# A change to a kernel

A Trainium2 kernel in raw Bass. Each change is traced through the code before it is run; then its result is given, and at the end why.

## The inputs

From the reference program:

~~~python
kernel_name = 'mk_adaln_ffn_d1_seqx_r4_5651e8'
_drawn_inputs = setup_inputs
def setup_inputs(seed: int=0):
    np.random.seed(seed)
    _w = jnp.asarray
    def _rec_inputs():
        import jax
        import jax.numpy as jnp
        _rk = jax.random.key(seed)
        x = 7.22e-05 + 1 * jax.random.normal(jax.random.fold_in(_rk, 1), (8, 512, 256), jnp.float32)
        _lenS = 512 - jax.random.randint(jax.random.fold_in(_rk, 7), (8,), 0, max(1, 512 // 4) + 1, jnp.int32)
        _lenS2 = 512 - jax.random.randint(jax.random.fold_in(_rk, 8), (8,), 0, max(1, 512 // 4) + 1, jnp.int32)
        cond_2048 = 0.997298 + 0.498944 * jax.random.normal(jax.random.fold_in(_rk, 11), (8, 512), jnp.float32)
        return (x, cond_2048)
    x, cond_2048 = _rec_inputs()
    def _L0_cond_setup():
        import jax, jax.numpy as jnp
        import numpy as np
        EPS_IN = 1e-05
        EPS_DM = 1e-08
        def _dcoef(weight, style):
            return jax.lax.rsqrt(jnp.einsum('oi,bi->bo', jnp.square(weight), jnp.square(style)) + EPS_DM)
        key = jax.random.key(seed)
        ks = jax.random.split(key, 7)
        B, S, H = (8, 256, 256)
        lim = 1.0 / np.sqrt(H)
        u = lambda k, shp: jax.random.uniform(k, shp, jnp.float32, -lim, lim)
        return {'x': jax.random.normal(ks[0], (B, S, H), jnp.float32), 'q_weight': u(ks[1], (H, H)), 'k_weight': u(ks[2], (H, H)), 'v_weight': u(ks[3], (H, H)), 'w_weight': u(ks[4], (H, H)), 'u_weight': u(ks[5], (H, H)), 'styles': jax.random.normal(ks[6], (B, 2 * H), jnp.float32) * 0.5 + 1.0, 'num_heads': 16}
    _L0_cond_all = _L0_cond_setup()
    _L0_cond_in = {k: v for k, v in _L0_cond_all.items() if k in ('q_weight', 'k_weight', 'v_weight', 'w_weight', 'u_weight')}
    del _L0_cond_all
    def _L0_ffn_setup():
        import jax, jax.numpy as jnp
        import numpy as np
        INT8_MAX = 127.0
        def _absmax_scale(x, axes):
            amax = jnp.max(jnp.abs(x), axis=axes, keepdims=True)
            return jnp.maximum(amax, 1e-12) / INT8_MAX
        key = jax.random.key(seed)
        k1, k2 = jax.random.split(key)
        lhs = jax.random.normal(k1, (4, 2048, 256), dtype=jnp.float32)
        rhs = jax.random.normal(k2, (256, 256), dtype=jnp.float32)
        return {'lhs': lhs, 'rhs': rhs}
    _L0_ffn_all = _L0_ffn_setup()
    _L0_ffn_in = {k: v for k, v in _L0_ffn_all.items() if k in ('rhs',)}
    del _L0_ffn_all
    return {'x': x, 'cond_2048': cond_2048, 'L0_cond_q_weight': _L0_cond_in['q_weight'], 'L0_cond_k_weight': _L0_cond_in['k_weight'], 'L0_cond_v_weight': _L0_cond_in['v_weight'], 'L0_cond_w_weight': _L0_cond_in['w_weight'], 'L0_cond_u_weight': _L0_cond_in['u_weight'], 'L0_ffn_rhs': _L0_ffn_in['rhs']}
def setup_inputs(seed=0):
    import zlib
    import numpy as np
    out = dict(_drawn_inputs(seed))
    spreads = {}
    factors = {}
    for name, (base, spread) in spreads.items():
        noise = np.random.default_rng([zlib.crc32(name.encode()), seed]).standard_normal(out[name].shape)
        drawn = base * np.exp(spread * noise) if base else spread * noise
        out[name] = jnp.asarray(drawn.astype(out[name].dtype))
    for name, factor in factors.items():
        out[name] = (out[name] * factor).astype(out[name].dtype)
    return out
~~~

## The kernel

This version passes the check below. Parts that the changes do not touch are left out, as marked.

~~~python
from contextlib import ExitStack
import concourse.bass as bass
from concourse import mybir
F32 = mybir.dt.float32
F32R = mybir.dt.float32r
BF16 = mybir.dt.bfloat16
I32 = mybir.dt.int32
ALU = mybir.AluOpType
ACT = mybir.ActivationFunctionType
AX = mybir.AxisListType
P = 128
INT8_MAX = 127.0
MAGIC = 1.5 * 2.0 ** 23
EPS_NORM, EPS_DEMOD, EPS_AMAX = 1e-5, 1e-8, 1e-12
# ... lines 15 to 22 left out
def step_fills(t, last):
# ... lines 24 to 42 left out
    ffn = [[("ffn", y, n)] if y >= 0 else [] for n in range(2)]
# ... lines 44 to 51 left out
def adaln_ffn_kernel(nc, x, cond, wq, wk, wv, ww, wu, rhs, out):
    B, S, H = x.shape
    NH, D = 16, H // 16
    KT = S // P
    HC = H // P
# ... lines 57 to 64 left out
    DV = 32
# ... lines 66 to 69 left out
    NW = 3
# ... lines 71 to 73 left out
    ORDER = [("cond", 0, 0), ("sums", 0, 0), ("xt", 0, 0), ("xt", 0, 1), ("sums", 0, 1), ("norms", 0, 0), ("fold", 0, 0),
# ... lines 75 to 81 left out
    USE = {key: n for n, key in enumerate(ORDER)}
# ... lines 83 to 86 left out
    with ctx:
        def sb(name, shape, dt=F32):
            return ctx.enter_context(nc.sbuf_tensor(name, shape, dt))
        def sem(name):
            return ctx.enter_context(nc.semaphore(name))
        ident = sb("ident", [P, P])
        ones = sb("ones", [P, P])
# ... lines 94 to 128 left out
        w_demod = sb("w_demod", [P, 2, HC, H])
# ... lines 130 to 137 left out
        o_raw = sb("o_raw", [P, S])
        den = sb("den", [P, S])
        den_t = sb("den_t", [P, S])
        inv_den = sb("inv_den", [P, S // DV, 2])
        inv_t = den_t
        HALF_S = S // 2
        o_n = sb("o_n", [P, 2, S])
# ... lines 145 to 148 left out
        y_q = sb("y_q", [P, KT, H])
        x_res = sb("x_res", [P, KT, H])
        res = sb("res", [P, KT, H])
        amax = sb("amax", [P, KT])
        y_scale = sb("y_scale", [P, 2, KT])
        y_inv = sb("y_inv", [P, KT])
        demod_rows = o_n[:, :, :].rearrange("p k h -> p (k h)")[0:B, 0:3 * H].rearrange(
            "b (m o) -> b m o", m=3)
        y_qt = sb("y_qt", [P, HC, S], BF16)
        y_int = sb("y_int", [P, KT, H], BF16)
        ident_b = sb("ident_b", [P, P], BF16)
# ... lines 160 to 165 left out
        scores = ctx.enter_context(nc.psum_tensor("scores", [P, 4, S], F32))
        o_acc = ctx.enter_context(nc.psum_tensor("o_acc", [P, S], F32))
        work = ctx.enter_context(nc.psum_tensor("work", [P, NW, S], F32))
        def first_bank(m):
            return scores[:, m, :] if m < 4 else o_acc[:, :]
        w_loaded = [sem(f"w_loaded{m}") for m in range(5)]
        rhs_loaded, cond_loaded = sem("rhs_loaded"), sem("cond_loaded")
        first_x = [sem(f"first_x{i}") for i in range(2)]
        rows_stored, rows_loaded, style_loaded = sem("rows_stored"), sem("rows_loaded"), sem("style_loaded")
        x_loaded, res_loaded, pool_stored = sem("x_loaded"), sem("res_loaded"), sem("pool_stored")
        stack_loaded = [sem(f"stack_loaded{g}") for g in range(HC)]
        shift_loaded = sem("shift_loaded")
        zero_loaded = [sem(f"zero_loaded{par}") for par in range(2)]
        pool_setup, const_ready = sem("pool_setup"), sem("const_ready")
        k_cleared = sem("k_cleared")
        q_cleared = [sem(f"q_cleared{par}") for par in range(2)]
        demod_summed, root_ready, demod_ready = sem("demod_summed"), sem("root_ready"), sem("demod_ready")
        weight_ready, w_sq_ready, rhs_ready = sem("weight_ready"), sem("w_sq_ready"), sem("rhs_ready")
        first_rows = sem("first_rows")
        cond_ready, split_hi, split_done = sem("cond_ready"), sem("split_hi"), sem("split_done")
        first_ready, first_hi, wu_ready, ww_ready = sem("first_ready"), sem("first_hi"), sem("wu_ready"), sem("ww_ready")
        cols_ready, demod_rows_ready = sem("cols_ready"), sem("demod_rows_ready")
        work_ready, work_freed = sem("work_ready"), sem("work_freed")
        wvs_ready, wd_ready = sem("wvs_ready"), sem("wd_ready")
        var_ready, rstd_ready, xn_ready, xt_ready = sem("var_ready"), sem("rstd_ready"), sem("xn_ready"), sem("xt_ready")
        hi_ready, low_ready, zero_stored = sem("hi_ready"), sem("low_ready"), sem("zero_stored")
        squares_ready, norms_summed, norms_ready = sem("squares_ready"), sem("norms_summed"), sem("norms_ready")
        flag_ready, fold_ready, v_ready = sem("flag_ready"), sem("fold_ready"), sem("v_ready")
        m_ready, m_freed = sem("m_ready"), sem("m_freed")
        shift_ready, last_stored = sem("shift_ready"), sem("last_stored")
        inverse_ready, demod_step = sem("inverse_ready"), sem("demod_step")
        st_ready, exp_done, pv_done, o_saved = sem("st_ready"), sem("exp_done"), sem("pv_done"), sem("o_saved")
        den_ready = sem("den_ready")
        o_normed, yq_ready, yqt_ready = sem("o_normed"), sem("yq_ready"), sem("yqt_ready")
# ... lines 200 to 205 stand in the diff
        block = ctx.enter_context(nc.Block())
        @block.sync
        def _(sp):
            def load_x(a):
                sp.dma_start(x_sb[:, :, :], x[a].rearrange("(k p) h -> p k h", p=P)).then_inc(x_loaded, 16)
                sp.dma_start(rows[:, 0, :], cond[a, 0:H].partition_broadcast(P)).then_inc(style_loaded, 16)
            def load_rows(a):
                sp.dma_start(rows[:, 1:4, :], rows_dram[a].partition_broadcast(P)).then_inc(rows_loaded, 16)
            def load_residual(z):
                sp.dma_start(x_res[:, :, :], x[z].rearrange("(k p) h -> p k h", p=P)).then_inc(res_loaded, 16)
            def wait(semaphore, value):
                sp.wait_ge(semaphore, value)
                sp.sem_inc(spare, 1)
            def zero_shift(par):
                for e in range(2):
                    sp.dma_start(q_stack[e * HALF + BIAS:e * HALF + ROWS, par, :, :].bitcast(F32), zero_dram[:, :, :]
# ... lines 222 to 233 left out
            def load_shift(a):
                wait(flag_ready, a + 1)
                small = sp.value_load(flag[0:1, 0:1], min_val=0, max_val=1)
                with sp.If(small == 1):
                    sp.sem_inc(shift_loaded, SHIFT)
# ... lines 239 to 249 left out
            sp.dma_start(x_sb[:, 0:2, :], first[:, 0:2, :]).then_inc(first_x[0], 16)
            sp.dma_start(rows[:, 0, :], cond[0, 0:H].partition_broadcast(P)).then_inc(style_loaded, 16)
            sp.dma_start(x_sb[:, 2:4, :], first[:, 2:4, :]).then_inc(first_x[1], 16)
            sp.wait_ge(w_loaded[WK], 16)
            sp.wait_ge(first_x[0], 16)
            for m, w in ((WV, wv), (WW, ww), (WU, wu)):
                sp.dma_start(w_nat[m], w.rearrange("(c p) i -> p c i", p=P)).then_inc(w_loaded[m], 16)
            sp.dma_start(rhs_nat, rhs.rearrange("(c p) o -> p c o", p=P)).then_inc(rhs_loaded, 16)
            sp.wait_ge(xt_ready, 2)
            load_x(1)
            sp.wait_ge(q_cleared[0], 1)
            load_stack(0, 0, 0)
            load_stack(0, 0, 1)
            sp.wait_ge(k_cleared, 1)
# ... lines 264 to 268 left out
            sp.wait_ge(demod_rows_ready, 1)
            sp.dma_start(rows_dram[:, :, :], demod_rows[:, :, :]).then_inc(rows_stored, 16)
            sp.wait_ge(q_cleared[1], 1)
            sp.wait_ge(k_cleared, 2)
            sp.wait_ge(zero_stored, 16)
            for t in range(B):
# ... lines 275 to 278 left out
                if y >= 0:
                    wait(res_added, 2 * y)
                    load_residual(y)
                if a < B:
                    if t == 0:
                        wait(rows_stored, 16)
                    wait(v_ready, a * KT)
                    wait(wd_ready, a)
                    load_rows(a)
                    if a + 1 < B:
                        wait(work_ready, USE[("xt", a, 1)] + 1)
                        load_x(a + 1)
                    for n in range(4):
                        for part in range(2):
                            load_stack(a, n, part)
                    load_shift(a)
            for z in (B - 2, B - 1):
# ... lines 296 to 304 stand in the diff
            sp.wait_ge(last_stored, 32)
            sp.wait_ge(pool_stored, 16 * (B - 1))
        @block.gpsimd
        def _(pool):
            nc.gpsimd.memset(ident[:, :], 0.0).then_inc(pool_setup, 1)
            pool.wait_ge(pool_setup, 1)
            nc.gpsimd.affine_select(out=ident[:, :], in_=ident[:, :], compare_op=ALU.not_equal, fill=1.0, base=0,
                                    pattern=[[-1, P]], channel_multiplier=1).then_inc(const_ready, 1)
            nc.gpsimd.memset(half[:, :], -0.5).then_inc(pool_setup, 1)
            nc.gpsimd.memset(ones[:, :], 1.0).then_inc(const_ready, 1)
            nc.gpsimd.memset(zero_rows, 0.0).then_inc(pool_setup, 1)
            pool.wait_ge(const_ready, 1)
            nc.gpsimd.tensor_copy(ident_b[:, :], ident[:, :]).then_inc(unit_ready, 1)
# ... lines 318 to 329 left out
            def demodulation():
# ... lines 331 to 335 left out
                nc.gpsimd.tensor_tensor(square, root, root, ALU.mult).then_inc(demod_step, 1)
                pool.wait_ge(demod_step, 1)
                nc.gpsimd.tensor_tensor(square, square, demod_sum[:, some, :], ALU.mult).then_inc(demod_step, 1)
                pool.wait_ge(demod_step, 2)
                nc.gpsimd.tensor_scalar(square, square, -0.5, 1.5, ALU.mult, ALU.add).then_inc(demod_step, 1)
                pool.wait_ge(demod_step, 3)
                nc.gpsimd.tensor_tensor(root, root, square, ALU.mult).then_inc(demod_step, 1)
                pool.wait_ge(demod_step, 4)
                nc.gpsimd.tensor_tensor(v_demod, v_demod, cond_t[:, HC:2 * HC, :], ALU.mult).then_inc(demod_ready, 1)
# ... lines 345 to 347 left out
            def scale_values(a):
                for c in range(HC):
                    last = nc.gpsimd.tensor_scalar(wv_scaled[:, c, :], wv_nat[:, c, :], cols[:, a, 2 + c:3 + c],
                                                   None, ALU.mult)
                last.then_inc(wvs_ready, 1)
            def demodulate_output(b):
# ... lines 354 to 356 left out
                    pool.wait_ge(rows_loaded, b * 16)
                for c in range(HC):
                    last = nc.gpsimd.tensor_tensor(w_demod[:, b % 2, c, :], ww_t[:, c, :], rows[:, 2, :], ALU.mult)
                last.then_inc(wd_ready, 1)
            def square(a, n):
                pool.wait_ge(hi_ready, a * 4 + (n + 1))
                nc.gpsimd.tensor_tensor(squares[:, n, :], parts[:, n, 0, :], parts[:, n, 0, :], ALU.mult
# ... lines 364 to 371 stand in the diff
            def store(z):
                pool.wait_ge(res_added, z * 2 + 2)
                pool.sem_inc(spare, 1)
                nc.gpsimd.dma_start(out[z].rearrange("(k p) h -> p k h", p=P), res[:, :, :]).then_inc(pool_stored, 16)
            inverse_root(0)
            square(0, 0)
# ... lines 378 to 385 left out
            for t in range(B):
                a, y = t + 1, t - 2
                if y >= 0:
                    pool.wait_ge(work_ready, USE[("y", y, 1)] + 1)
# ... lines 390 to 405 left out
        def _(act):
# ... lines 407 to 415 left out
            def rounded(m, dst, done):
                nc.scalar.activation(dst, first_bank(m).rearrange("p (c o) -> p c o", c=HC), ACT.Copy).then_inc(done, 1)
            def roots(chunks, done):
                act.wait_ge(demod_summed, done)
                nc.scalar.activation(demod[:, chunks, :], demod_sum[:, chunks, :], ACT.Sqrt).then_inc(root_ready, 1)
            def first_features(c):
                use = USE[("xt", 0, c)]
                act.wait_ge(work_ready, use + 1)
                nc.scalar.activation(x_t[:, 0, c, :], work[:, use % NW, :], ACT.Copy).then_inc(first_hi, 1)
# ... lines 425 to 437 left out
            def high_part(a, n):
# ... lines 439 to 443 left out
                else:
                    use = USE[("k" if n % 2 else "q", a, n // 2)]
                    bank = work[:, use % NW, :]
                    act.wait_ge(work_ready, use + 1)
                    act.wait_ge(stack_loaded[n // 2], a * STACK)
                scale = cols[:, a, n // 2:n // 2 + 1] if n % 2 == 0 else 1.0
                nc.scalar.activation(parts[:, n, 0, :], bank, ACT.Copy, scale=scale).then_inc(hi_ready, 1)
# ... lines 451 to 455 left out
            def exponentials(r):
                for u in (2 * r, 2 * r + 1):
                    act.wait_ge(st_ready, u + 1)
                    if u % 2 == 0 and r >= RING:
                        act.wait_ge(pv_done, r - RING + 1)
                    pair = 2 * (u % 2)
                    nc.scalar.activation(probs[:, r % RING, pair:pair + 2, :], scores[:, pair:pair + 2, :],
                                         ACT.Exp).then_inc(exp_done, 1)
            def save_first(pair):
                act.wait_ge(pv_done, KT * (2 * pair + 1))
                if pair > 0:
                    act.wait_ge(o_normed, pair)
                nc.scalar.activation(o_raw[:, :], o_acc[:, :], ACT.Copy, scale=in_half[:, 0:1])
                nc.scalar.activation(den[:, :], o_acc[:, :], ACT.Copy, scale=in_half[:, 1:2]).then_inc(o_saved, 1)
# ... lines 470 to 485 left out
            act.wait_ge(work_ready, use + 1)
# ... lines 487 to 491 left out
            for t in range(B):
                a = t + 1
                for i in range(SUPER):
                    exponentials(t * ROUNDS + 2 * i)
                    if i in (2, 6):
                        save_first(2 * t + i // 4)
                    exponentials(t * ROUNDS + 2 * i + 1)
                    if a < B:
                        if i == 3:
                            high_part(a, 0)
                            high_part(a, 1)
# ... lines 503 to 513 stand in the diff
            def link(instruction):
                instruction.then_inc(dve_step, 1)
                chain.count += 1
                dve.wait_ge(dve_step, chain.count)
            def ready(*key):
                use = USE[key]
                assert use == taken.count, key
                taken.count += 1
                dve.wait_ge(work_ready, use + 1)
                return work[:, use % NW, :]
            def split(hi, lo, value):
                link(nc.vector.tensor_copy(hi, value))
                link(nc.vector.tensor_tensor(lo, value, hi, ALU.subtract))
# ... lines 527 to 531 left out
            def measure():
# ... lines 533 to 539 left out
                nc.vector.tensor_scalar(var_eps[:, :], mv[:, :, 1], EPS_NORM, None, ALU.add).then_inc(var_ready, 1)
# ... lines 541 to 546 left out
            def features(a, c):
                split(x_t[:, 0, c, :], x_t[:, 1, c, :], ready("xt", a, c))
                dve.sem_inc(work_freed, 1)
                dve.sem_inc(xt_ready, 1)
            def low_part(a, n):
# ... lines 552 to 561 left out
                if a > 0:
                    dve.wait_ge(low_ready, a * 4 + (n + 1))
                    dve.sem_inc(work_freed, 1)
            def skip_matrix(a):
                bank = ready("fold", a, 0).rearrange("p (c o) -> p c o", c=HC)
                split(vs_w[:, 0, :, H:2 * H], vs_w[:, 1, :, H:2 * H], bank)
                dve.sem_inc(work_freed, 1)
                dve.sem_inc(fold_ready, 1)
            def v_and_skip(b, k):
# ... lines 571 to 581 left out
                dve.wait_ge(v_ready, b * KT + (k + 1))
                dve.sem_inc(work_freed, 1)
# ... lines 584 to 587 left out
            def bound_flag(a):
                link(nc.vector.tensor_copy(norm_row[:, :], ready("norms", a, 0)[0:1, 0:P]))
                dve.sem_inc(work_freed, 1)
# ... lines 591 to 599 left out
            def row_shift(a):
# ... lines 601 to 605 left out
                with dve.Else():
                    for k in range(KT):
                        for h in range(NH):
                            n = k * NH + h
                            dve.wait_ge(m_ready, a * M_USES + (n + 1))
                            nc.vector.reduce_max(row_max[:, k, h:h + 1], work[:, n % NW, :], AX.X).then_inc(m_freed, 1)
# ... lines 612 to 620 left out
            def add_second(pair):
                dve.wait_ge(pv_done, KT * (2 * pair + 2))
                dve.wait_ge(o_saved, 2 * pair + 1)
                nc.vector.scalar_tensor_tensor(den[:, :], o_acc[:, :], in_half[:, 0:1], den[:, :], ALU.mult, ALU.add
                                               ).then_inc(den_ready, 1)
                nc.vector.scalar_tensor_tensor(o_raw[:, :], o_acc[:, :], in_half[:, 1:2], o_raw[:, :], ALU.mult, ALU.add
                                               ).then_inc(o_saved, 1)
            def invert(pair):
                dve.wait_ge(den_ready, pair + 1)
                link(nc.vector.transpose(den_t[:, :], den[:, :]))
                by_half = den_t[:, :].rearrange("p (b e d) -> p b e d", e=2, d=D)
                for e in range(2):
                    last = nc.vector.reciprocal(inv_den[:, :, 1 - e], by_half[:, :, e, 0])
                link(last)
                link(nc.vector.transpose(inv_t[:, :].rearrange("p (b e d) -> p b e d", e=2, d=D),
                                         inv_den[:, :, :].unsqueeze(3).broadcast_to([P, S // DV, 2, D])))
            def normalise(pair):
# ... lines 638 to 650 stand in the diff
                    dve.wait_ge(product_t, i + 1)
                    bank = work[:, USE[("y", z, i)] % NW, :]
                else:
                    bank = ready("y", z, i)
                link(nc.vector.tensor_tensor(y_q[:, two, :], bank.rearrange("p (k o) -> p k o", k=2),
                                             skip[:, z % 2, two, :], ALU.add))
                if z < B - 1:
                    dve.sem_inc(work_freed, 1)
            def quantise(z, i):
                two = slice(2 * i, 2 * i + 2)
                y, scale = y_q[:, two, :], y_scale[:, z % 2, two]
# ... lines 662 to 681 stand in the diff
                                             ALU.max))
                dve.sem_inc(yqt_ready, 1)
                dve.sem_inc(work_freed, 1)
# ... lines 685 to 703 stand in the diff
                dve.sem_inc(work_freed, 1)
                link(nc.vector.tensor_reduce(rhs_amax[:, :], rhs_t[:, :, :], AX.X, ALU.max, apply_absolute_value=True))
                link(nc.vector.tensor_scalar(rhs_scale[:, :], rhs_amax[:, :], EPS_AMAX, 1.0 / INT8_MAX,
                                             ALU.max, ALU.mult))
                link(nc.vector.reciprocal(rhs_inv[:, :], rhs_scale[:, :]))
                for c in range(HC):
                    link(nc.vector.tensor_scalar(rhs_t[:, c, :], rhs_t[:, c, :], rhs_inv[:, c:c + 1], -INT8_MAX,
                                                 ALU.mult, ALU.max))
                link(nc.vector.tensor_scalar(rhs_t[:, :, :], rhs_t[:, :, :], INT8_MAX, MAGIC, ALU.min, ALU.add))
                for c in range(HC):
                    last = nc.vector.tensor_scalar(rhs_diag[:, c, :], ident[:, :], rhs_scale[:, c:c + 1], None, ALU.mult)
                last.then_inc(rhs_ready, 1)
            def right_integers():
                nc.vector.tensor_scalar(rhs_q[:, :, :], ready("rhs", 0, 1).rearrange("p (c o) -> p c o", c=HC), MAGIC,
                                        None, ALU.subtract).then_inc(work_freed, 1)
            def right_scales():
                nc.vector.tensor_copy(rhs_scale_row[:, :], ready("rhs", 0, 2)[:, 0:H]).then_inc(work_freed, 1)
# ... lines 721 to 732 left out
            dve.sem_inc(work_freed, 1)
            nc.vector.tensor_tensor(cond_sq[:, :, :], cond_t[:, :, :], cond_t[:, :, :], ALU.mult).then_inc(cond_ready, 1)
            def rest(m, hi, lo, done):
                dve.wait_ge(split_hi, done)
                nc.vector.tensor_tensor(lo, first_bank(m).rearrange("p (c o) -> p c o", c=HC), hi, ALU.subtract
                                        ).then_inc(split_done, 1)
            def sums(i, chunks):
# ... lines 740 to 743 left out
                dve.sem_inc(work_freed, 1)
# ... lines 745 to 747 left out
            for i in range(2):
                two = slice(2 * i, 2 * i + 2)
# ... lines 750 to 758 left out
            nc.vector.tensor_scalar(var_eps[:, :], mv[:, :, 1], EPS_NORM, None, ALU.add).then_inc(var_ready, 1)
# ... lines 760 to 769 left out
            nc.vector.scalar_tensor_tensor(cols[:, :, 0:2].rearrange("p b c -> p c b"), demod[:, 0:HC, :], float(D) ** -0.5,
                                           demod[:, HC:2 * HC, :], ALU.mult, ALU.mult).then_inc(cols_ready, 1)
            for c in range(HC):
# ... lines 773 to 775 left out
                dve.sem_inc(work_freed, 1)
# ... lines 777 to 784 left out
            nc.vector.reciprocal(demod[:, other_chunks, :], demod[:, other_chunks, :]).then_inc(inverse_ready, 1)
# ... lines 786 to 797 left out
            dve.sem_inc(work_freed, 1)
# ... lines 799 to 801 left out
            dve.sem_inc(work_freed, 1)
            link(nc.vector.tensor_copy(demod_rows[:, 2, :], ready("rows", 0, 1)[0:B, 0:H]))
            dve.sem_inc(work_freed, 1)
# ... lines 805 to 809 left out
            dve.sem_inc(work_freed, 1)
            link(nc.vector.tensor_copy(rows[:, 3, :], ready("row", 0, 1)[:, 0:H]))
            dve.sem_inc(work_freed, 1)
            dve.sem_inc(first_rows, 1)
            for t in range(B):
# ... lines 815 to 820 left out
                else:
# ... lines 822 to 825 left out
                    normalise(2 * z + 1)
                v_and_skip(t, 3)
                if t == B - 1:
                    integers(y, 1)
                    add_skip(z, 0)
                    product(y, 0)
                    product(y, 1)
                    quantise(z, 0)
                    add_skip(z, 1)
                    add_second(2 * t)
                    invert(2 * t)
                    normalise(2 * t)
                    quantise(z, 1)
                    integers(z, 0)
# ... lines 840 to 845 stand in the diff
                features(a, 1)
                if y >= 0:
                    integers(y, 1)
                if a + 1 < B:
                    modulate(a + 1)
                    measure()
                if z >= 0:
                    add_skip(z, 0)
                if y >= 0:
                    product(y, 0)
                if z >= 0:
                    quantise(z, 0)
# ... lines 858 to 867 left out
                if z >= 0:
                    add_skip(z, 1)
                normalise(2 * t)
                if y >= 0:
                    product(y, 1)
                if t == 0:
                    right_integers()
                if z >= 0:
                    quantise(z, 1)
                skip_matrix(a)
                largest_norms(a)
                bound_flag(a)
                v_and_skip(a, 0)
                if t == 0:
                    right_scales()
# ... lines 883 to 898 stand in the diff
                return nc.tensor.transpose(dst, src, ident[0:rows, 0:rows])
            def claim(*key):
                use = USE[key]
                if use >= NW:
                    pe.wait_ge(work_freed, use - NW + 1)
                return work[:, use % NW, :]
            def scores_of(r):
                t, g, kt = r // ROUNDS, r % ROUNDS // KT, r % KT
# ... lines 907 to 922 left out
            def values_of(r):
                t, g, kt = r // ROUNDS, r % ROUNDS // KT, r % KT
                if g == 0:
                    pe.wait_ge(v_ready, t * KT + kt + 1)
                if kt == 0 and r > 0:
                    pe.wait_ge(o_saved, r // KT)
# ... lines 929 to 932 left out
                last.then_inc(pv_done, 1)
            def x_transposed(a, c):
# ... lines 935 to 939 left out
                last.then_inc(work_ready, 1)
            def projected(kind, a, g):
# ... lines 942 to 944 left out
                if a == 0:
# ... lines 946 to 949 left out
                    bank, done = scores[:, 2 * g + m, :], first_ready
                else:
                    bank, done = claim(kind, a, g), work_ready
# ... lines 953 to 956 left out
                last.then_inc(done, 1)
            def skip_matrix(a):
# ... lines 959 to 966 left out
                last.then_inc(work_ready, 1)
            def values(b, k):
# ... lines 969 to 975 left out
                last.then_inc(work_ready, 1)
# ... lines 977 to 983 left out
            def norms_transposed(a):
                pe.wait_ge(norms_ready, a + 1)
                bank = work[:, USE[("norms", a, 0)] % NW, :]
                transpose(bank[0:1, 0:P], norm_max[:, :]).then_inc(work_ready, 1)
            def row_maxima(a, uses_done):
# ... lines 989 to 993 left out
                with pe.Else():
                    pe.wait_ge(work_freed, uses_done)
                    for g in range(HC):
                        pe.wait_ge(stack_loaded[g], a * STACK + STACK)
                    for k in range(KT):
                        for h in range(NH):
                            n = k * NH + h
                            if n >= NW:
                                pe.wait_ge(m_freed, a * M_USES + (n - NW + 1))
                            rows_of = slice(h // NP * HALF, h // NP * HALF + BIAS)
                            nc.tensor.matmul(work[:, n % NW, :], q_stack[rows_of, a % 2, h % NP, k * P:(k + 1) * P],
                                             k_stack[rows_of, a % 2, h % NP, :], start=True, stop=True
                                             ).then_inc(m_ready, 1)
                    pe.wait_ge(m_freed, a * M_USES + (M_USES - 1))
                    for k in range(KT):
                        last = transpose(work[0:NH, 0, k * P:(k + 1) * P], row_max[:, k, :])
# ... lines 1010 to 1021 stand in the diff
                    pe.wait_ge(wd_ready, z + 1)
                bank = claim("y", z, i)
                for k in range(2):
                    tok = slice((2 * i + k) * P, (2 * i + k + 1) * P)
                    for c in range(HC):
# ... lines 1027 to 1070 stand in the diff
                for kc in range(HC):
                    for c in range(HC):
                        last = transpose(bank[:, c * H + kc * P:c * H + (kc + 1) * P],
                                         rhs_nat[:, kc, c * P:(c + 1) * P])
                last.then_inc(work_ready, 1)
            def right_integers():
                pe.wait_ge(rhs_ready, 1)
                bank = claim("rhs", 0, 1)
# ... lines 1079 to 1082 left out
                last.then_inc(work_ready, 1)
            def right_scales():
                bank = claim("rhs", 0, 2)
# ... lines 1086 to 1088 left out
                last.then_inc(work_ready, 1)
# ... lines 1090 to 1154 left out
            def rows_of_first():
                pe.wait_ge(demod_rows_ready, 1)
                bank = claim("row", 0, 0)
                nc.tensor.matmul(bank[:, :], first_batch[:, :], demod_rows[:, 0:2, :].rearrange("b m o -> b (m o)"),
                                 start=True, stop=True).then_inc(work_ready, 1)
                bank = claim("row", 0, 1)
                nc.tensor.matmul(bank[:, 0:H], first_batch[:, :], demod_rows[:, 2, :],
                                 start=True, stop=True).then_inc(work_ready, 1)
            def keep_clock(bank, n):
                for _ in range(n):
                    nc.tensor.matmul(bank[:, 0:P], ones[:, :], ident[:, :], start=True, stop=True)
# ... lines 1166 to 1171 left out
            last.then_inc(work_ready, 1)
# ... lines 1173 to 1196 left out
            summed(bank, WK, 1).then_inc(work_ready, 1)
# ... lines 1198 to 1208 left out
            summed(bank, WU, 2).then_inc(work_ready, 1)
            projected("q", 0, 1)
            projected("k", 0, 1)
            pe.wait_ge(work_freed, USE[("norms", 0, 0)] - NW + 1)
# ... lines 1213 to 1217 left out
            for n, ms in enumerate(((WV, WW), (WU,))):
                bank = claim("rows", 0, n)
# ... lines 1220 to 1222 left out
                last.then_inc(work_ready, 1)
            row_maxima(0, PROLOGUE_USES)
            for t in range(B):
                for i in range(SUPER):
                    r = t * ROUNDS + 2 * i
                    scores_of(r)
                    if r > 0:
                        values_of(r - 2)
                        values_of(r - 1)
                    scores_of(r + 1)
# ... lines 1233 to 1251 stand in the diff
    import numpy as _np
    import concourse.bacc as _bacc
    from concourse import mybir as _mybir
    from concourse.bass_utils import run_bass_kernel_spmd as _run
    nc = _bacc.Bacc("TRN2", target_bir_lowering=False, num_devices=1)
    arrays, args = {}, []
    for name in _INS:
# ... lines 1259 to 1266 left out
~~~

## The check

Each version is built for the chip and then run in the instruction-level simulator with its race detector on. The run must end, and the outputs must be finite and agree with the reference within bounds. A version can fail by a data race, a semaphore race, a deadlock, NaN or inf, wrong values, a read of memory that it has not written, or a refusal by the build. The simulator fills memory that was never written with NaN and refuses most reads of bytes that still belong to an earlier tile.

## Change 1, to the kernel above

~~~diff
--- before.py
+++ after.py
@@ -200,6 +200,8 @@
         last_normed = sem("last_normed")
         res_ready, res_added = sem("res_ready"), sem("res_added")
         last_added, integers_t, product_t = sem("last_added"), sem("integers_t"), sem("product_t")
+        first_normed, last_inv, last_scaled = sem("first_normed"), sem("last_inv"), sem("last_scaled")
+        last_clipped, last_copied = sem("last_clipped"), sem("last_copied")
         dve_step = sem("dve_step")
         unit_ready, half_ready = sem("unit_ready"), sem("half_ready")
         spare = sem("spare")
@@ -296,9 +298,8 @@
                 wait(res_added, 2 * z)
                 load_residual(z)
             for i in range(2):
-                if i == 0:
-                    sp.wait_ge(res_added, 2 * (B - 1) + 1)
-                else:
+                sp.wait_ge(res_added, 2 * (B - 1) + 1 + i)
+                if i == 1:
                     sp.wait_ge(last_added, 1)
                 sp.dma_start(out[B - 1, 2 * i * P:2 * (i + 1) * P, :].rearrange("(k p) h -> p k h", p=P),
                              res[:, 2 * i:2 * i + 2, :]).then_inc(last_stored, 16)
@@ -364,8 +365,8 @@
                                         ).then_inc(squares_ready, 1)
             def add_residual(z):
                 pool.wait_ge(res_loaded, z * 16 + 16)
-                for i in range(1 if z == B - 1 else 2):
-                    two = slice(2 * i, 2 * i + 2)
+                for i in range(2):
+                    two = slice(2 * i, 2 * i + 2) if z < B - 1 or i == 0 else slice(2, 3)
                     pool.wait_ge(res_ready, z * 2 + (i + 1))
                     nc.gpsimd.tensor_tensor(res[:, two, :], res[:, two, :], x_res[:, two, :], ALU.add
                                             ).then_inc(res_added, 1)
@@ -503,11 +504,20 @@
                         if i == 4:
                             high_part(a, 2)
                             high_part(a, 3)
-            for i in range(2):
-                act.wait_ge(integers_t, i + 1)
-                nc.scalar.activation(y_qt[:, :, 2 * i * P:2 * (i + 1) * P],
-                                     scores[:, 2 + i, :].rearrange("p (c t) -> p c t", c=HC), ACT.Copy, bias=-MAGIC
-                                     ).then_inc(yqt_ready, 1)
+            def last_scales(i):
+                for k in (2 * i, 2 * i + 1):
+                    act.wait_ge(last_inv, i + 1)
+                    nc.scalar.activation(y_q[:, k, :], y_q[:, k, :], ACT.Copy, scale=y_inv[:, k:k + 1], bias=MAGIC
+                                         ).then_inc(last_scaled, 1)
+            def last_integers(k):
+                act.wait_ge(integers_t, k + 1)
+                nc.scalar.activation(y_qt[:, :, k * P:(k + 1) * P],
+                                     scores[:, k, 0:H].rearrange("p (c t) -> p c t", c=HC),
+                                     ACT.Copy, bias=-MAGIC).then_inc(last_copied, 1)
+            last_scales(0)
+            last_scales(1)
+            for k in range(KT):
+                last_integers(k)
         @block.vector
         def _(dve):
             chain, taken = Tally(), Tally()
@@ -638,13 +648,26 @@
                 if pair == 0:
                     dve.wait_ge(rows_stored, 16)
                 dve.wait_ge(o_saved, 2 * pair + 2)
-                if pair < 2 * B - 1:
-                    nc.vector.tensor_tensor(o_n[:, pair % 2, :], o_raw[:, :], inv_t[:, :], ALU.mult).then_inc(o_normed, 1)
-                else:
-                    for i in range(2):
-                        tokens = slice(i * HALF_S, (i + 1) * HALF_S)
-                        nc.vector.tensor_tensor(o_n[:, pair % 2, tokens], o_raw[:, tokens], inv_t[:, tokens], ALU.mult
-                                                ).then_inc(last_normed, 1)
+                nc.vector.tensor_tensor(o_n[:, pair % 2, :], o_raw[:, :], inv_t[:, :], ALU.mult).then_inc(o_normed, 1)
+            def invert_one(src, e):
+                link(nc.vector.transpose(den_t[:, :], src))
+                by_half = den_t[:, :].rearrange("p (b e d) -> p b e d", e=2, d=D)
+                nc.vector.memset(inv_den[:, :, e], 0.0)
+                link(nc.vector.reciprocal(inv_den[:, :, 1 - e], by_half[:, :, e, 0]))
+                link(nc.vector.transpose(inv_t[:, :].rearrange("p (b e d) -> p b e d", e=2, d=D),
+                                         inv_den[:, :, :].unsqueeze(3).broadcast_to([P, S // DV, 2, D])))
+            def last_pair_first():
+                dve.wait_ge(o_saved, 2 * (2 * B - 1) + 1)
+                invert_one(den[:, :], 1)
+                nc.vector.tensor_tensor(o_n[:, 1, :], o_raw[:, :], inv_t[:, :], ALU.mult).then_inc(first_normed, 1)
+            def last_pair_second():
+                dve.wait_ge(pv_done, KT * 4 * B)
+                dve.wait_ge(first_normed, 1)
+                invert_one(o_acc[:, :], 0)
+                for i in range(2):
+                    tokens = slice(i * HALF_S, (i + 1) * HALF_S)
+                    nc.vector.tensor_tensor(o_raw[:, tokens], o_acc[:, tokens], inv_t[:, tokens], ALU.mult
+                                            ).then_inc(last_normed, 1)
             def add_skip(z, i):
                 two = slice(2 * i, 2 * i + 2)
                 if z == B - 1:
@@ -662,20 +685,28 @@
                 link(nc.vector.tensor_reduce(amax[:, two], y, AX.X, ALU.max, apply_absolute_value=True))
                 link(nc.vector.tensor_scalar(scale, amax[:, two], EPS_AMAX, 1.0 / INT8_MAX, ALU.max, ALU.mult))
                 link(nc.vector.reciprocal(y_inv[:, two], scale))
-                if z < B - 1:
-                    for k in range(2):
-                        last = nc.vector.tensor_scalar(y_q[:, 2 * i + k, :], y[:, k, :], y_inv[:, 2 * i + k:2 * i + k + 1],
-                                                       MAGIC, ALU.mult, ALU.add)
-                    link(last)
-                    nc.vector.tensor_scalar(y_int[:, two, :], y, MAGIC, INT8_MAX, ALU.subtract, ALU.min
-                                            ).then_inc(yq_ready, 1)
-                    return
                 for k in range(2):
                     last = nc.vector.tensor_scalar(y_q[:, 2 * i + k, :], y[:, k, :], y_inv[:, 2 * i + k:2 * i + k + 1],
-                                                   -INT8_MAX, ALU.mult, ALU.max)
+                                                   MAGIC, ALU.mult, ALU.add)
                 link(last)
-                nc.vector.tensor_scalar(y_q[:, two, :], y_q[:, two, :], INT8_MAX, MAGIC, ALU.min, ALU.add
+                nc.vector.tensor_scalar(y_int[:, two, :], y, MAGIC, INT8_MAX, ALU.subtract, ALU.min
                                         ).then_inc(yq_ready, 1)
+            def last_scales(i):
+                two = slice(2 * i, 2 * i + 2)
+                y, scale = y_q[:, two, :], y_scale[:, 1, two]
+                link(nc.vector.tensor_reduce(amax[:, two], y, AX.X, ALU.max, apply_absolute_value=True))
+                link(nc.vector.tensor_scalar(scale, amax[:, two], EPS_AMAX, 1.0 / INT8_MAX, ALU.max, ALU.mult))
+                nc.vector.reciprocal(y_inv[:, two], scale).then_inc(last_inv, 1)
+            def last_clipped_at(k):
+                dve.wait_ge(last_scaled, k + 1)
+                nc.vector.tensor_scalar(y_q[:, k, :], y_q[:, k, :], MAGIC - INT8_MAX, MAGIC + INT8_MAX, ALU.max, ALU.min
+                                        ).then_inc(last_clipped, 1)
+            def last_product(k):
+                if k == 0:
+                    dve.wait_ge(pool_stored, 16 * (B - 1))
+                dve.wait_ge(product_t, 2 + k + 1)
+                return nc.vector.scalar_tensor_tensor(res[:, k, :], scores[:, k, 0:H],
+                                                      y_scale[:, 1, k:k + 1], rhs_scale_row[:, :], ALU.mult, ALU.mult)
             def integers(z, i):
                 link(nc.vector.tensor_scalar(y_qt[:, :, 2 * i * P:2 * (i + 1) * P],
                                              ready("yqt", z, i).rearrange("p (c t) -> p c t", c=HC), -INT8_MAX, None,
@@ -685,19 +716,14 @@
             def product(z, i):
                 if i == 0 and z > 0:
                     dve.wait_ge(pool_stored, z * 16)
-                if z == B - 1:
-                    dve.wait_ge(product_t, 2 + i + 1)
-                    bank = scores[:, i, :]
-                else:
-                    bank = ready("ffn", z, i)
+                bank = ready("ffn", z, i)
                 for k in range(2):
                     q = 2 * i + k
                     last = nc.vector.scalar_tensor_tensor(res[:, q, :], bank[:, k * H:(k + 1) * H],
                                                           y_scale[:, z % 2, q:q + 1], rhs_scale_row[:, :],
                                                           ALU.mult, ALU.mult)
                 link(last)
-                if z < B - 1:
-                    dve.sem_inc(work_freed, 1)
+                dve.sem_inc(work_freed, 1)
                 dve.sem_inc(res_ready, 1)
             def right_features():
                 link(nc.vector.tensor_copy(rhs_t[:, :, :], ready("rhs", 0, 0).rearrange("p (c k) -> p c k", c=HC)))
@@ -840,6 +866,7 @@
                     integers(z, 1)
                     product(z, 0)
                     product(z, 1)
+                    last_pair_first()
                     taken.count += 2
                     break
                 features(a, 0)
@@ -883,16 +910,23 @@
                 if z >= 0:
                     integers(z, 0)
                 row_shift(a)
-            add_second(2 * B - 1)
-            invert(2 * B - 1)
-            normalise(2 * B - 1)
-            for i in range(2):
-                add_skip(B - 1, i)
-                quantise(B - 1, i)
-            product(B - 1, 0)
-            product(B - 1, 1)
+            last_pair_second()
+            add_skip(B - 1, 0)
+            last_scales(0)
+            add_skip(B - 1, 1)
+            last_clipped_at(0)
+            last_clipped_at(1)
+            last_scales(1)
+            last_clipped_at(2)
+            last_clipped_at(3)
+            last_product(0)
+            link(last_product(1))
+            dve.sem_inc(res_ready, 1)
+            link(last_product(2))
+            dve.sem_inc(res_ready, 1)
+            link(last_product(3))
             dve.wait_ge(res_loaded, 16 * B)
-            nc.vector.tensor_tensor(res[:, 2:4, :], res[:, 2:4, :], x_res[:, 2:4, :], ALU.add).then_inc(last_added, 1)
+            nc.vector.tensor_tensor(res[:, 3, :], res[:, 3, :], x_res[:, 3, :], ALU.add).then_inc(last_added, 1)
         @block.tensor
         def _(pe):
             def transpose(dst, src, rows=P):
@@ -1010,12 +1044,6 @@
                     last.then_inc(m_ready, 1)
                     pe.wait_ge(m_freed, a * M_USES + M_USES)
                 pe.nop()
-            def transpose_pair(bank, src, i, done):
-                for c in range(HC):
-                    for k in range(2):
-                        last = transpose(bank[:, (2 * c + k) * P:(2 * c + k + 1) * P],
-                                         src[:, 2 * i + k, c * P:(c + 1) * P])
-                last.then_inc(done, 1)
             def output(z, i):
                 pe.wait_ge(o_normed, 2 * z + 2)
                 if i == 0:
@@ -1027,44 +1055,56 @@
                         last = nc.tensor.matmul(bank[:, k * H:(k + 1) * H], o_n[:, c, tok], w_demod[:, z % 2, c, :],
                                                 start=(c == 0), stop=(c == HC - 1))
                 last.then_inc(work_ready, 1)
-            def last_output(z, i, c):
-                if c == 0:
+            def last_output(z, i, stage):
+                if stage == 0:
                     pe.wait_ge(o_normed, 2 * z + 1)
                     pe.wait_ge(wd_ready, z + 1)
                     bank = claim("y", z, i)
                 else:
+                    bank = work[:, USE[("y", z, i)] % NW, :]
+                if stage == 1:
+                    pe.wait_ge(first_normed, 1)
+                if stage == 2:
                     pe.wait_ge(last_normed, i + 1)
-                    bank = work[:, USE[("y", z, i)] % NW, :]
                 for k in range(2):
                     tok = slice((2 * i + k) * P, (2 * i + k + 1) * P)
-                    last = nc.tensor.matmul(bank[:, k * H:(k + 1) * H], o_n[:, c, tok], w_demod[:, z % 2, c, :],
-                                            start=(c == 0 and k == 0), stop=(c == HC - 1 and k == 1))
-                last.then_inc(work_ready if c == 0 else product_t, 1)
+                    src = o_raw[:, tok] if stage == 2 else o_n[:, stage, tok]
+                    last = nc.tensor.matmul(bank[:, k * H:(k + 1) * H], src, w_demod[:, z % 2, min(stage, 1), :],
+                                            start=(stage == 0 and k == 0), stop=(stage == 2 and k == 1))
+                if stage == 0:
+                    last.then_inc(work_ready, 1)
+                elif stage == 2:
+                    last.then_inc(product_t, 1)
             def quantised_transposed(z, i):
                 pe.wait_ge(yq_ready, z * 2 + (i + 1))
-                if z == B - 1:
-                    transpose_pair(scores[:, 2 + i, :], y_q, i, integers_t)
-                else:
-                    pe.wait_ge(unit_ready, 1)
-                    bank = claim("yqt", z, i)
-                    for c in range(HC):
-                        for k in range(2):
-                            last = nc.tensor.matmul(bank[:, (2 * c + k) * P:(2 * c + k + 1) * P],
-                                                    y_int[:, 2 * i + k, c * P:(c + 1) * P], ident_b[:, :],
-                                                    start=True, stop=True)
-                    last.then_inc(work_ready, 1)
+                pe.wait_ge(unit_ready, 1)
+                bank = claim("yqt", z, i)
+                for c in range(HC):
+                    for k in range(2):
+                        last = nc.tensor.matmul(bank[:, (2 * c + k) * P:(2 * c + k + 1) * P],
+                                                y_int[:, 2 * i + k, c * P:(c + 1) * P], ident_b[:, :],
+                                                start=True, stop=True)
+                last.then_inc(work_ready, 1)
+            def last_transposed(k):
+                pe.wait_ge(last_clipped, k + 1)
+                for c in range(HC):
+                    last = transpose(scores[:, k, c * P:(c + 1) * P], y_q[:, k, c * P:(c + 1) * P])
+                last.then_inc(integers_t, 1)
+            def last_int_product(k):
+                pe.wait_ge(last_copied, k + 1)
+                for c in range(HC):
+                    last = nc.tensor.matmul(scores[:, k, 0:H], y_qt[:, c, k * P:(k + 1) * P],
+                                            rhs_q[:, c, :], start=(c == 0), stop=(c == HC - 1))
+                last.then_inc(product_t, 1)
             def int_product(z, i):
                 pe.wait_ge(yqt_ready, z * 2 + (i + 1))
-                if z == B - 1:
-                    bank, done = scores[:, i, :], product_t
-                else:
-                    bank, done = claim("ffn", z, i), work_ready
+                bank = claim("ffn", z, i)
                 for k in range(2):
                     tok = slice((2 * i + k) * P, (2 * i + k + 1) * P)
                     for c in range(HC):
                         last = nc.tensor.matmul(bank[:, k * H:(k + 1) * H], y_qt[:, c, tok], rhs_q[:, c, :],
                                                 start=(c == 0), stop=(c == HC - 1))
-                last.then_inc(done, 1)
+                last.then_inc(work_ready, 1)
             def right_features():
                 pe.wait_ge(rhs_loaded, 16)
                 bank = claim("rhs", 0, 0)
@@ -1233,19 +1273,20 @@
                     fill(t, i)
             values_of(B * ROUNDS - 2)
             values_of(B * ROUNDS - 1)
-            def keep_busy(n):
-                for _ in range(n):
-                    nc.tensor.matmul(o_acc[:, 0:P], ones[:, :], ident[:, :], start=True, stop=True)
             z = B - 1
-            keep_clock(scores[:, 0, :], 12)
             last_output(z, 0, 1)
             last_output(z, 1, 1)
-            keep_busy(10)
-            quantised_transposed(z, 0)
-            keep_busy(7)
-            quantised_transposed(z, 1)
-            int_product(z, 0)
-            int_product(z, 1)
+            keep_clock(scores[:, 0, :], 6)
+            last_output(z, 0, 2)
+            last_output(z, 1, 2)
+            keep_clock(o_acc[:, :], 12)
+            last_transposed(0)
+            last_transposed(1)
+            keep_clock(o_acc[:, :], 4)
+            last_transposed(2)
+            last_transposed(3)
+            for k in range(KT):
+                last_int_product(k)
 _INS = ['x', 'cond_2048', 'L0_cond_q_weight', 'L0_cond_k_weight', 'L0_cond_v_weight', 'L0_cond_w_weight',
         'L0_cond_u_weight', 'L0_ffn_rhs']
 def kernel(**inputs):
~~~

### Trace

1. The hunks in order.
 - Five new semaphores: `first_normed`, `last_inv`, `last_scaled`, `last_clipped`, `last_copied`.
 - Sync: the final stores wait `res_added` 2(B-1)+1+i, and `last_added` for i=1.
 - Pool: `add_residual(B-1)` gains i=1 on `res[:, 2:3]`.
 - ACT tail: `last_scales` on `y_q` in place, `last_integers(k)` from `scores[:, k, 0:H]` to `y_qt`.
 - DVE: `normalise` loses its last-pair branch. `invert_one`, `last_pair_first` and `last_pair_second` touch `den_t`, `inv_den`, `o_n[:, 1]`, `o_raw`, `o_acc`.
 - DVE: `quantise` and `product` lose their last-batch branches. `last_scales`, `last_clipped_at` and `last_product` are new, with a new tail order.
 - PE: `last_output` has three stages; `last_transposed(k)` and `last_int_product(k)` use bank `scores[:, k]`; `keep_clock` fillers move.

2. Algebra of the split pair. `save_first` sets `o_raw` to `o_acc` times `in_half[:, 0:1]` and `den` to `o_acc` times `in_half[:, 1:2]`; `add_second` swaps the masks. The old `invert` writes `inv_den[:, :, 1 - e]` from `by_half[:, :, e, 0]`, so denominators in sub-rows e serve values in sub-rows 1-e. The first half has denominators at e=1: `invert_one(den, 1)` zeroes `inv_den[:, :, 1]` and fills index 0. The zeroed side of `o_raw` then meets factor 0. The second half calls `invert_one(o_acc, 0)`: index 0 is zeroed, index 1 filled, and denominator rows times 0 give 0. Could a zero be inverted? No: the masked side of `den` is never passed to the reciprocal. Could unused rows of `o_acc` be NaN? The old masks would have spread that NaN, so they are finite. The sum of the stages equals the old product.

3. Ordering in `invert_one`. The `memset` carries no increment, while the following reciprocal is linked, and the next transpose reads both. The Trainium skill states that the VectorE queue is strict FIFO, and the linked reciprocal sits between memset and reader, so the memset has finished once the reciprocal's count arrives. The earlier transpose of `inv_den` is linked, so the second memset does not overwrite bytes being read. `den_t` is rewritten in `last_pair_second` only after `first_normed` 1, which the reader of `inv_t` raises. The transpose reads one PSUM tensor; VectorE may read PSUM.

4. `last_pair_first`, B=8: the wait is `o_saved` 2·15+1 = 31. Pairs 0 to 14 contribute 30, and `save_first(15)` the 31st, itself waiting `o_normed` 15. `normalise(14)`, the 15th increment, stands earlier in the same DVE branch, so there is no cycle. The old reader of `o_n[:, 1]` is the output of batch 6; both its banks were awaited by `add_skip(6, i)` before this.

5. PE and `o_acc`. The last `values_of` group waits `o_saved` 124//4 = 31, met by ACT. `pv_done` ends at 128, and `KT * 4 * B` = 128. Does PE overwrite `o_acc` while DVE reads it? After the values PE runs stage 1 in `work`, six fillers in `scores[:, 0]`, then stage 2, which waits `last_normed` 2 before the first `keep_clock(o_acc...)`. That second increment comes from the last reader of `o_acc`. The same wait orders stage 2's reads of `o_raw`. `first_normed` orders stage 1's read of `o_n[:, 1]`, and DVE does not wait for stage 1 anywhere before raising `last_normed`.

6. Accumulation. Stage 0 sets start only at k=0, clearing the bank; k=1 finds clear bits and overwrites. Stages 1 and 2 use start False and add. `min(stage, 1)` chooses chunk 1 of `w_demod` for both. The fillers use `scores` and `o_acc`, not these `work` banks. The call sites of stage 0 are left out; a third argument 0 keeps its meaning, and `work_ready` still rises there once.

7. `product_t`: stage 2 gives 1 and 2; `last_int_product` gives 3 to 6. `add_skip` waits 1 and 2; `last_product(k)` waits 3+k. All increments come from PE in order.

8. The `y_q` relay. `add_skip(7, 0)` is linked, DVE `last_scales(0)` raises `last_inv` 1, and ACT scales k=0,1, raising `last_scaled` 1, 2. Meanwhile DVE writes `y_q[:, 2:4]`, which is disjoint. `last_clipped_at(0)` waits 1 and raises `last_clipped` 1. ACT then needs `last_inv` 2 before it copies integers; DVE reaches that after clips 0 and 1, which need only scaled 1, 2. No cycle appears. `y_scale[:, 1]` matches 7 % 2 = 1. ACT takes a per-partition scale and a constant bias, as its affine step permits. Rounding by MAGIC and then clipping to MAGIC±127 selects the same integers as clipping first.

9. The `scores` banks. Transposes k=0..3 wait `last_clipped` k+1 and write bank k; ACT copies after `integers_t` k+1; `last_int_product(k)` rewrites bank k after `last_copied` k+1; DVE reads after `product_t` 3+k. Does k=1 disturb a read of bank 0? No, one bank per k. The fillers in bank 0 come before transpose 0 on PE, and matmuls finish in program order. Were the exponentials done with bank 0 when the fillers begin? They feed the last `values_of`, whose waits are in left-out lines, but DVE needed the resulting `pv_done`, and the old tail placed fillers in the same bank directly after `values_of`. Stage 1 sits before them now as well.

10. `y_qt`. ACT overwrites it after `integers_t`, which follows batch 6's integer products on PE; DVE also awaited those through `product(6, i)`. `yqt_ready` and `yq_ready` lose only batch 7's increments, whose waits went with them.

11. Residual tail. `last_product(0)` waits `pool_stored` 112 = 16·7, so the store of batch 6 has left `res`. `last_product(1)` is linked and `res_ready` becomes 15; Pool adds 0:2. `last_product(2)` is linked and `res_ready` becomes 16; Pool adds `res[:, 2:3]` and `res_added` becomes 16. DVE links `last_product(3)`, waits `res_loaded` 128 and adds row 3 alone. Sync's second store waits `res_added` 16 and `last_added` 1, covering rows 2 and 3. No row is added twice.

12. Names. `HALF_S` is still used; `keep_busy` and `transpose_pair` have no printed caller left. No buffers grow. The riskiest new access is the overwriting of `o_acc` by fillers after the direct DVE reads; `pe.wait_ge(last_normed, i + 1)` at i=1 closes it. What remains open is the builder's view of a VectorE transpose out of PSUM, which no printed rule forbids. The forecast is a pass.

Verdict before the run: it passes the check (chance of passing: 82 in 100).

### Result

The version passed the check. It also gave the right result on a Trainium2 chip.

## Why change 1 passed

A near version failed with a data race:

~~~text
PsumBankConflict: PSUM bank conflict (core 0): Activation READ(scores) and the earlier PE WRITE(scores) both use PSUM bank 2, partitions 0-31, and nothing orders them: the earlier instruction is PE instruction #1836 and engine Activation is only synchronized with PE instructions through #1834.
Prior Instruction I-8306 :  PE Matmult out=[dt.float32@scores_set+1408:[[2048, 128], [1, 128]]] in=[dt.float32@ident_set:[[128, 128], [1, 128]], dt.float32@y_q_set+384:[[1024, 128], [1, 128]]] start_tensor_calc=True stop_tensor_calc=True is_transpose=True tile_size=(128, 128) tile_position=(0, 0)  update:S[integers_t]++1
[cut]
~~~

From that version to this one:

~~~diff
--- before.py
+++ after.py
@@ -513,5 +513,5 @@
                 act.wait_ge(integers_t, k + 1)
                 nc.scalar.activation(y_qt[:, :, k * P:(k + 1) * P],
-                                     scores[:, 2 + k // 2, k % 2 * H:(k % 2 + 1) * H].rearrange("p (c t) -> p c t", c=HC),
+                                     scores[:, k, 0:H].rearrange("p (c t) -> p c t", c=HC),
                                      ACT.Copy, bias=-MAGIC).then_inc(last_copied, 1)
             last_scales(0)
@@ -706,5 +706,5 @@
                     dve.wait_ge(pool_stored, 16 * (B - 1))
                 dve.wait_ge(product_t, 2 + k + 1)
-                return nc.vector.scalar_tensor_tensor(res[:, k, :], scores[:, k // 2, k % 2 * H:(k % 2 + 1) * H],
+                return nc.vector.scalar_tensor_tensor(res[:, k, :], scores[:, k, 0:H],
                                                       y_scale[:, 1, k:k + 1], rhs_scale_row[:, :], ALU.mult, ALU.mult)
             def integers(z, i):
@@ -1089,11 +1089,10 @@
                 pe.wait_ge(last_clipped, k + 1)
                 for c in range(HC):
-                    last = transpose(scores[:, 2 + k // 2, (k % 2 * HC + c) * P:(k % 2 * HC + c + 1) * P],
-                                     y_q[:, k, c * P:(c + 1) * P])
+                    last = transpose(scores[:, k, c * P:(c + 1) * P], y_q[:, k, c * P:(c + 1) * P])
                 last.then_inc(integers_t, 1)
             def last_int_product(k):
                 pe.wait_ge(last_copied, k + 1)
                 for c in range(HC):
-                    last = nc.tensor.matmul(scores[:, k // 2, k % 2 * H:(k % 2 + 1) * H], y_qt[:, c, k * P:(k + 1) * P],
+                    last = nc.tensor.matmul(scores[:, k, 0:H], y_qt[:, c, k * P:(k + 1) * P],
                                             rhs_q[:, c, :], start=(c == 0), stop=(c == HC - 1))
                 last.then_inc(product_t, 1)
@@ -1281,8 +1280,8 @@
             last_output(z, 0, 2)
             last_output(z, 1, 2)
-            keep_clock(scores[:, 0, :], 12)
+            keep_clock(o_acc[:, :], 12)
             last_transposed(0)
             last_transposed(1)
-            keep_clock(scores[:, 0, :], 4)
+            keep_clock(o_acc[:, :], 4)
             last_transposed(2)
             last_transposed(3)
~~~

The easiest place to break is the per-chunk tail. ACT copies integers of chunk k out of PSUM while PE transposes chunk k+1, and nothing orders the two. `act.wait_ge(integers_t, k + 1)` only covers chunk k. The line that keeps it right is `last = transpose(scores[:, k, c * P:(c + 1) * P], ...)` with ACT's read at `scores[:, k, 0:H]`: each chunk has its own bank.

The near version used bank `2 + k // 2`, so chunks 0 and 1 shared bank 2. The message names the write at 1408 = 2·512 + 384, source `y_q` + 384: chunk 1, c=1, instruction #1836. ACT was synchronized through #1834, which fits chunk 0's last transpose, so the reader is likely ACT's copy of chunk 0. The columns differ, yet the pair is a conflict: the message and the Trainium skill's PSUM page both put the rule at bank × quadrant.

The same sharing held for products in `scores[:, k // 2, ...]`, which DVE reads while PE writes the neighbouring chunk (likely the next conflict, not run).

Spreading over banks 0 to 3 puts chunk 0 in bank 0, so the fillers after stage 2 move to `o_acc`. That is free because stage 2 waits `last_normed` up to 2, raised by the last DVE read of `o_acc`.

The trace in hindsight. The forecast was right. Step 9 decided it: "one bank per k", with `integers_t`, `last_copied` and `product_t` ordering each bank's own traffic. Step 5 closed the moved fillers through `last_normed` 2. The recounts hold: `o_saved` 31, `pv_done` 128, `pool_stored` 112, `res_added` 16. Step 9 leaned partly on the old tail, since the waits in `values_of` are left out; step 6 assumed the third argument of unseen stage 0 calls. The result settles both for this run, along with step 12's doubt about a VectorE transpose reading PSUM; the chip run gave the right result too.

To carry over. When a tail is split into smaller chunks that PE writes while ACT or DVE reads an earlier chunk, check that chunks in flight together lie in different PSUM banks, since disjoint columns of one bank still conflict; then check that fillers avoid the banks now in use.
